# A change to a kernel

A Trainium2 kernel in raw Bass for eight cores. Each change is traced through the code before it is run; then its result is given, and at the end why.

## The inputs

The reference program's inputs, by name, type and shape, before any split over the cores:

~~~text
L0_attn_x: float32 [16, 1024, 256]
L0_attn_W_ret: float32 [256, 256]
L0_attn_b_ret: float32 [256]
L0_attn_ln1_scale: float32 [256]
L0_attn_ln1_bias: float32 [256]
L0_attn_W1: float32 [256, 1024]
L0_attn_b1: float32 [1024]
L0_attn_W2: float32 [1024, 256]
L0_attn_b2: float32 [256]
L0_attn_ln2_scale: float32 [256]
L0_attn_ln2_bias: float32 [256]
L0_ffn_W_fc: float32 [1024, 256]
L0_ffn_ln_w: float32 [1024]
L0_ffn_ln_b: float32 [1024]
L0_ffn_W_proj: float32 [256, 1024]
~~~

## The kernel

This version passes the check below. Parts that the changes do not touch are left out, as marked.

~~~python
from contextlib import ExitStack
import concourse.bass as bass
from concourse import mybir
F32 = mybir.dt.float32
F16 = mybir.dt.float16
U32 = mybir.dt.uint32
ALU = mybir.AluOpType
ACT = mybir.ActivationFunctionType
AX_X = mybir.AxisListType.X
P = 128
H = 256
F = 1024
KC = H // P
FC = F // P
TILES = 4
# ... lines 16 to 22 left out
NORM_SCALE = 2.0 ** 10
PART_SCALE = 2.0 ** 14
GATE_SCALE = 2.0 ** 6
EPS = 1e-5
COLUMNS, _next = {}, 0
for _name, _width in (("b_ret", KC), ("s1", KC), ("bias1", KC), ("b1", FC), ("ln_w", FC), ("ln_b", FC)):
    COLUMNS[_name] = (_next, _next + _width)
    _next += _width
N_COLUMNS = _next
# ... lines 32 to 46 stand in the diff
VARIANCE_AT, CENTRE_AT, OUT_AT = 1, 2, {2: (3, 4), 3: (3, 5)}
OUT_FIRST_AT = (1, 2)
PARTS_AT = 5
def preln_retention_ffn_ternary_kernel(nc, x, W_ret, W1, W2, W_fcT, W_projT, columns, b_rows, out):
    B, S, _ = x.shape
# ... lines 52 to 58 left out
    with ExitStack() as ctx:
        def sb(name, shape, dt=F32):
            return ctx.enter_context(nc.sbuf_tensor(name, shape, dt))
        def sem(name):
            return ctx.enter_context(nc.semaphore(name))
        wret_hi, wret_lo = sb("wret_hi", [P, KC, H], F16), sb("wret_lo", [P, KC, H], F16)
        w1_hi, w1_lo = sb("w1_hi", [P, KC, F], F16), sb("w1_lo", [P, KC, F], F16)
        w2_hi, w2_lo = sb("w2_hi", [P, FC, H], F16), sb("w2_lo", [P, FC, H], F16)
        qfc = sb("qfc", [P, KC, F], F16)
        qproj = sb("qproj", [P, FC, H], F16)
        wret_raw, w1_raw = sb("wret_raw", [P, KC, H]), sb("w1_raw", [P, KC, F])
        wfc_raw, wproj_raw = sb("wfc_raw", [P, KC, F]), sb("wproj_raw", [P, FC, H])
        cols = sb("cols", [P, N_COLUMNS])
        bret_half, b1_full, gate_col = sb("bret_half", [P, KC]), sb("b1_full", [P, FC]), sb("gate_col", [P, FC])
        rows = sb("rows", [P, len(ROWS), H])
        cs_row, bp_row = sb("cs_row", [P, H]), sb("bp_row", [P, H])
        def column(name):
            return cols[:, slice(*COLUMNS[name])]
        s1_row, hbias_row, b2_row, s2_row, bias2_row = (rows[:, n] for n in range(len(ROWS)))
        ident, ones = sb("ident", [P, P]), sb("ones", [P, P])
        halves = sb("halves", [P, TOK])
# ... lines 80 to 86 stand in the diff
        sq_sum, sq_all = sb("sq_sum", [P, 8]), sb("sq_all", [P, 8])
        root, pow2, ipow2, part_inv = (sb(n, [P, 8]) for n in ("root", "pow2", "ipow2", "part_inv"))
        w1_inv, w1s_total = sb("w1_inv", [P, KC]), sb("w1s_total", [P, 1])
        ret_scale, w1_scale, w2_scale, gate_back, lnb_back = (
            sb(n, [P, 1]) for n in ("ret_scale", "w1_scale", "w2_scale", "gate_back", "lnb_back"))
        lnb_scaled, rest = sb("lnb_scaled", [P, FC]), sb("rest", [P, 2 * FC])
# ... lines 93 to 106 left out
        scratch = [work[:, 4 * n:4 * n + 4].rearrange("p c n -> p (c n)") for n in range(2)]
        g_sum = [work[:, 2 * n:2 * n + 2] for n in range(2)]
        x0_of = [x0, z, x0, x0]
        x1_of = [x1[:, 0], x1[:, 1], wproj_raw[:, 0:TILES], w1_raw[:, 0].rearrange("p (t n) -> p t n", n=H)]
        x2T_second = w1_raw[:, 1].bitcast(F16).rearrange("p (h c n) -> p h c n", h=2, n=TOK)
# ... lines 112 to 114 left out
        w1_product = y[:].rearrange("p s t n -> p s (t n)")
        w2_junk = g2T_hi[:].rearrange("p c n -> p (c n)").bitcast(F32)
        VARIANCE = {"x": (NORM_SCALE ** -2, EPS * NORM_SCALE ** -2), "h": (NORM_SCALE ** -2, EPS),
                    "z": (1.0, EPS), "1": (NORM_SCALE ** -2, EPS * NORM_SCALE ** -2)}
        parts = wret_raw[:].rearrange("p c n -> p (c n)").bitcast(F16).rearrange("p (c m) -> p c m", m=P)
        part_rows = w1_raw[:, 0, 0:H]
        pick_cs, pick_bp = w1_raw[:, 0, H:H + P], w1_raw[:, 0, H + P:2 * H]
        LN = ("x", "h", "z", "1")
        bn = {n: sb(f"bn_{n}", [P, TILES, 6]) for n in LN}
        mv = {n: sb(f"mv_{n}", [P, TILES, 2]) for n in LN}
        var_eps = {n: sb(f"var_eps_{n}", [P, TILES]) for n in LN + ("g",)}
        neg_mean = {n: sb(f"neg_mean_{n}", [P, TILES]) for n in LN}
# ... lines 127 to 131 left out
        front = [ctx.enter_context(nc.psum_tensor(f"front{j}", [P, HALF], F32)) for j in range(2)]
# ... lines 133 to 136 left out
        def ring_banks(first):
            return [ring[first][:], ring[first + 1][:]]
        def transposed_to(last_x2=False):
            return [bank[:].rearrange("p t d -> p (t d)") for bank in acc] if last_x2 else [bank[:] for bank in front]
# ... lines 141 to 147 stand in the diff
        totals_ret, totals_w1, totals_w2, totals_abs = (
            sem(n) for n in ("totals_ret", "totals_w1", "totals_w2", "totals_abs"))
        dve_setup = sem("dve_setup")
        ret_scaled, w1_scaled, w2_scaled = sem("ret_scaled"), sem("w1_scaled"), sem("w2_scaled")
# ... lines 152 to 158 stand in the diff
        parts_zeroed, parts_ready, picks_ready = sem("parts_zeroed"), sem("parts_ready"), sem("picks_ready")
        part_sums, parts_copied, part_totals, ternary_rows_ready = (
            sem(n) for n in ("part_sums", "parts_copied", "part_totals", "ternary_rows_ready"))
        x_first = [sem("x_first0"), sem("x_first1")]
        x_loaded, y_stored = [sem("x_loaded0"), sem("x_loaded1")], [sem("y_stored0"), sem("y_stored1")]
        bn_done = {n: sem(f"bn_done_{n}") for n in LN}
        st_ready = {n: sem(f"st_ready_{n}") for n in LN}
        eps_added = {n: sem(f"eps_added_{n}") for n in LN + ("g",)}
        rs_done = {n: sem(f"rs_done_{n}") for n in LN + ("g",)}
        x0_ready, xbias_ready = sem("x0_ready"), sem("xbias_ready")
        x0_transposed, x0_hi, x0_lo = sem("x0_transposed"), sem("x0_hi"), sem("x0_lo")
        gates_ready, tanh_ready, scan_ready = sem("gates_ready"), sem("tanh_ready"), sem("scan_ready")
        ret_back, hs_ready = sem("ret_back"), sem("hs_ready")
        xhat_ready, hmul_done, hres_ready = sem("xhat_ready"), sem("hmul_done"), sem("hres_ready")
        xh_transposed, xh_hi, xh_lo = sem("xh_transposed"), sem("xh_hi"), sem("xh_lo")
        up1, gelu1, g1_hi, g1_lo = sem("up1"), sem("gelu1"), sem("g1_hi"), sem("g1_lo")
        down1, z_ready = sem("down1"), sem("z_ready")
        zn_done, zmul_done, z_shifted, x1_ready = (sem(n) for n in ("zn_done", "zmul_done", "z_shifted", "x1_ready"))
        x2_ready, x1b_ready, gback_ready = sem("x2_ready"), sem("x1b_ready"), sem("gback_ready")
        x2_transposed, x2_hi, x2_lo = sem("x2_transposed"), sem("x2_hi"), sem("x2_lo")
        up2, gelu2 = sem("up2"), sem("gelu2")
        g2_hi, g2_lo, squared = sem("g2_hi"), sem("g2_lo"), sem("squared")
        g_started, g_added, sq_added = sem("g_started"), sem("g_added"), sem("sq_added")
        g_totals, sq_totals, g_means, g_diff = (
            sem(n) for n in ("g_totals", "sq_totals", "g_means", "g_diff"))
        down2, centred, y_ready = sem("down2"), sem("centred"), sem("y_ready")
        x0_first = sem("x0_first")
# ... lines 186 to 190 left out
        def back_at(k):
            return BACK_SECOND_AT if k == 0 else RET_AT
# ... lines 193 to 198 left out
        def statx_at(k):
            return {0: STATX0_AT, 1: STATX1_AT}.get(k, STATX_AT)
# ... lines 201 to 211 left out
        def _(sp):
# ... lines 213 to 216 left out
            def weight(dst, src, name):
                sp.dma_start(dst, src.rearrange("(c p) d -> p c d", p=P)).then_inc(loaded[name], 16)
            for j in range(2):
                sp.dma_start(x_in[:, 0, 2 * j:2 * j + 2], tokens(x_flat, 0, 2 * j, 2)).then_inc(x_first[j], 16)
            weight(wret_raw[:], W_ret, "W_ret")
            weight(w1_raw[:], W1, "W1")
            load(1)
            weight(w2_raw, W2, "W2")
# ... lines 225 to 231 stand in the diff
                    load(k + 3)
                if runs(k - 2):
                    b = k - 2
                    step = store_tiles(b)
# ... lines 236 to 242 left out
        def _(pool):
            pool.memset(warm[:], 1.0).then_inc(constants, 1)
            pool.memset(ones[:], 1.0).then_inc(constants, 1)
            pool.memset(ident[:], 0.0).then_inc(constants, 1)
            pool.wait_ge(constants, 3)
            pool.affine_select(out=ident[:], in_=ident[:], compare_op=ALU.not_equal, fill=1.0,
                               base=0, pattern=[[-1, P]], channel_multiplier=1).then_inc(constants, 1)
# ... lines 250 to 265 stand in the diff
            def normalise(dst, src, n, done, first=0):
                for t in range(first, TILES):
                    last = pool.tensor_scalar(dst[:, t], src[:, t], neg_mean[n][:, t:t + 1],
                                              rstd[n][:, t:t + 1], ALU.add, ALU.mult)
# ... lines 270 to 287 stand in the diff
                    .then_inc(gback_ready, 1)
            def add_bias(b):
                pool.tensor_tensor(x_bias[:, b % 2], x_in[:, b % 2], over_tiles(bias2_row), ALU.add)\
                    .then_inc(xbias_ready, 1)
            def add_square(b, c):
# ... lines 293 to 296 left out
                pool.tensor_tensor(total, total, square[:, square_home(b, c)], ALU.add).then_inc(sq_added, 1)
# ... lines 298 to 300 left out
            def residual(b):
                pool.wait_ge(xhat_ready, nth(b, 1, 1))
                pool.tensor_tensor(h_res[:, b % 2], xhat[:], over_tiles(s1_row), ALU.mult).then_inc(hmul_done, 1)
                pool.wait_ge(hmul_done, nth(b, 1, 1))
                pool.tensor_tensor(h_res[:, b % 2], h_res[:, b % 2], over_tiles(hbias_row), ALU.add)\
                    .then_inc(hres_ready, 1)
            def x2_out(b):
                inverse_root("1", b)
                normalise(x2, x1_of[b], "1", x2_ready)
            def add_row(b):
# ... lines 311 to 313 left out
                pool.tensor_tensor(x1_of[b], x1_of[b], over_tiles(bp_row), ALU.add).then_inc(x1b_ready, 1)
            def pick_rows():
                pool.wait_ge(b1_ready, 1)
                for pick, base, step in ((pick_cs, P // 2 - 1, -1), (pick_bp, -P // 2, 1)):
                    pool.affine_select(out=pick, in_=ones[:], compare_op=ALU.is_ge, fill=0.0,
                                       base=base, pattern=[[0, P]], channel_multiplier=step).then_inc(picks_ready, 1)
            def z_normalised(k):
                inverse_root("z", k)
# ... lines 322 to 325 left out
            def z_to_x1(k):
                pool.wait_ge(zmul_done, k)
                pool.tensor_tensor(x1_of[k], x1_of[k], x_bias[:, k % 2], ALU.add).then_inc(x1_ready, 1)
# ... lines 329 to 363 left out
            def second_layers():
# ... lines 365 to 376 left out
                for c in range(1, squares_added(LAST) + 1):
                    add_square(LAST, c)
                    if c == 1:
                        gate_roots(2)
# ... lines 381 to 397 stand in the diff
            first_layers()
            second_layers()
        @block.scalar
        def _(act):
            act.dma_start(cols[:], columns).then_inc(loaded["cols"], 16)
            act.wait_ge(constants, 2)
            act.activation(warm_act[:], ones[:, 0:1], ACT.Gelu_apprx_tanh)
            def high_parts(b, dst, transposed, done, banks=transposed_to()):
                for m in range(KC):
                    act.wait_ge(transposed, nth(b, KC, m + 1))
                    act.activation(dst[:, m], banks[m], ACT.Copy).then_inc(done, 1)
            def gates_tanh(b):
                for m in range(KC):
# ... lines 411 to 420 stand in the diff
                raw = (wfc_raw, wproj_raw)[n]
                chunks = raw.shape[1] // 2
                flat = raw[:, half * chunks:(half + 1) * chunks].rearrange("p c d -> p (c d)")
                dst = scratch[n][:, half * F:(half + 1) * F]
                act.activation(dst, flat, ACT.Sign, bias=nthr[:, n:n + 1], scale=-1.0).then_inc(signs_done, 1)
                act.wait_ge(signs_done, 2 * n + half + 1)
                act.activation(dst, dst, ACT.Relu).then_inc(below_done[n], 1)
            def w2_high(half):
                cut = slice(half * FC // 2, (half + 1) * FC // 2)
                act.activation(w2_hi[:, cut], w2_raw[:, cut], ACT.Copy, scale=part_inv[:, S_W2:S_W2 + 1])\
                    .then_inc(w2_hi_done, 1)
            def gelu_second(b, c):
                g = ring[c % NG]
                act.wait_ge(up2, nth(b, FC, c + 1))
                act.activation(g[:], g[:], ACT.Gelu, scale=1.0 / NORM_SCALE).then_inc(gelu2, 1)
            def squares(b, c):
                if c == 0:
                    dst = g_sum[b % 2][:, 1]
                    if b >= 2:
                        act.wait_ge(sq_totals, nth(b - 2, 1, 1))
                else:
                    dst = square[:, square_home(b, c)]
                    if nth(b, FC - 1, c) > SQ:
                        act.wait_ge(sq_added, nth(b, FC - 1, c) - SQ)
                act.activation(dst, ring[c % NG][:], ACT.Square).then_inc(squared, 1)
# ... lines 446 to 449 left out
            def gelu_and_high(k, c):
# ... lines 451 to 455 left out
                act.activation(g1T_hi[:, c], g[:], ACT.Copy, scale=part_inv[:, S_GELU:S_GELU + 1])\
                    .then_inc(g1_hi, 1)
            def step(k):
                for c in range(FC):
# ... lines 460 to 465 left out
                    if k == 0 and c == TANH_SECOND_AT:
                        gates_tanh(k + 1)
                    if k == 0 and c in BELOW_AT:
                        below(*BELOW_AT[c])
# ... lines 470 to 473 left out
                for c in range(FC):
                    if k == 1:
                        second(k - 1, c)
                    if c == (XHAT_AT if k == 1 else 0) and runs(k + 1):
# ... lines 478 to 483 stand in the diff
                squares(b, c)
                if c == 0:
                    start_sum(b)
            def second_layers():
# ... lines 488 to 492 left out
            act.wait_ge(loaded["W_ret"], 16)
            act.activation(square[:, 0], wret_raw[:].rearrange("p c n -> p (c n)"), ACT.Square,
                           accum_out=sq_sum[:, S_RET:S_RET + 1]).then_inc(sums_ret, 1)
# ... lines 496 to 499 left out
            act.wait_ge(loaded["W1"], 16)
            for kc in range(KC):
                act.activation(w1_junk[:, kc], w1_raw[:, kc], ACT.Square, accum_out=w1_sq[:, kc:kc + 1])\
# ... lines 503 to 505 left out
            act.wait_ge(loaded["W2"], 16)
            act.activation(w2_junk, w2_raw.rearrange("p c n -> p (c n)"), ACT.Square,
                           accum_out=sq_sum[:, S_W2:S_W2 + 1]).then_inc(sums_w2, 1)
            high_parts(1, x0T_hi, x0_transposed, x0_hi, ring_banks(0))
            act.wait_ge(w1_scaled, 2)
# ... lines 511 to 521 stand in the diff
            second_layers()
        @block.vector
        def _(dve):
            count = [0]
            def go(instruction):
                count[0] += 1
                instruction.then_inc(dve_setup, 1)
            def settle():
                dve.wait_ge(dve_setup, count[0])
            def link(instruction):
                go(instruction)
                settle()
            def small_columns():
                dve.wait_ge(loaded["cols"], 16)
                for n, name in enumerate(("b1", "bias1", "ln_w", "ln_b")):
                    go(dve.tensor_reduce(out=small[:, n:n + 1], in_=column(name), axis=AX_X, op=ALU.max,
                                         apply_absolute_value=True))
                go(dve.tensor_tensor(s1_sq[:], column("s1"), column("s1"), ALU.mult))
                link(dve.tensor_scalar(bret_half[:], column("b_ret"), 0.5, None, ALU.mult))
                go(dve.tensor_tensor(sq_sum[:, S_B1:S_BIAS1 + 1], small[:, 0:2], small[:, 0:2], ALU.mult))
                link(dve.tensor_tensor(sq_sum[:, S_LNW:S_LNB + 1], small[:, 2:4], small[:, 2:4], ALU.mult))
            def power_roots(n, squares):
                link(dve.tensor_scalar(sq_all[:, n], squares, 2.0 ** -120, 4.0, ALU.max, ALU.mult))
                link(dve.tensor_scalar(root[:, n].bitcast(U32), sq_all[:, n].bitcast(U32), 1, 0x7F800000,
                                       ALU.logical_shift_right, ALU.bitwise_and))
                link(dve.reciprocal(ipow2[:, n], root[:, n]))
            def powers(n, done, value):
                dve.tensor_scalar(part_inv[:, n], ipow2[:, n], PART_SCALE * 2.0 ** -64, None, ALU.mult)\
                    .then_inc(done, 1)
                link(dve.tensor_scalar(pow2[:, n], root[:, n], 2.0 ** 64, None, ALU.mult))
                dve.wait_ge(done, value)
            def retention_scale():
                dve.wait_ge(totals_ret, 1)
                power_roots(slice(S_RET, S_RET + 1), ring[0][:, 0:1])
                powers(slice(S_RET, S_RET + 1), ret_scaled, 1)
                dve.tensor_scalar(ret_scale[:], pow2[:, S_RET:S_RET + 1], 0.5 / (NORM_SCALE * PART_SCALE), None,
                                  ALU.mult).then_inc(ret_scaled, 1)
            def retention_low():
                dve.wait_ge(wret_hi_done, 1)
                dve.scalar_tensor_tensor(wret_lo[:], wret_raw[:], part_inv[:, S_RET:S_RET + 1], wret_hi[:],
                                         ALU.mult, ALU.subtract).then_inc(wret_lo_done, 1)
            def w1_squares():
                dve.wait_ge(sums_w1, KC)
                link(dve.tensor_tensor(w1s_sq[:], w1_sq[:], s1_sq[:], ALU.mult))
                for n, src in ((S_W1, w1s_sq), (S_W1_RAW, w1_sq)):
                    dve.tensor_reduce(out=sq_sum[:, n:n + 1], in_=src[:], axis=AX_X, op=ALU.add)\
                        .then_inc(squares_w1, 1)
            def w1_root():
                dve.wait_ge(totals_w1, 1)
                power_roots(slice(S_W1, S_W1 + 1), ring[2][:, 0:1])
            def w1_scales():
                powers(slice(S_W1, S_W1 + 1), w1_scaled, 1)
                dve.tensor_scalar(w1_inv[:], column("s1"), part_inv[:, S_W1:S_W1 + 1], None, ALU.mult)\
                    .then_inc(w1_scaled, 1)
                link(dve.tensor_scalar(w1_scale[:], pow2[:, S_W1:S_W1 + 1], 1.0 / (NORM_SCALE * PART_SCALE), None,
                                       ALU.mult))
            def hidden_sums():
                go(dve.tensor_copy(sq_all[:, S_W1_RAW:S_BIAS1 + 1], ring[2][:, 1:4]))
# ... lines 580 to 585 stand in the diff
                link(dve.tensor_tensor(gelu_sq, gelu_sq, sq_all[:, S_BIAS1:S_BIAS1 + 1], ALU.mult))
                link(dve.tensor_scalar(gelu_sq, gelu_sq, float(KC), sq_all[:, S_B1:S_B1 + 1], ALU.mult, ALU.add))
# ... lines 588 to 594 stand in the diff
                dve.tensor_scalar(thr[:], abs_sums_all, 0.5 / (H * F), 0.5e-6, ALU.mult, ALU.add)\
# ... lines 596 to 619 stand in the diff
                flat, flat_dst = (t[:, cut].rearrange("p c d -> p (c d)") for t in (raw, dst))
                dve.wait_ge(below_done[n], half + 1)
# ... lines 622 to 629 stand in the diff
                settle()
                for src, at, left in sources:
                    go(dve.tensor_tensor(left, src[:], parts[:, :, at], ALU.subtract))
                settle()
                for _, at, left in sources:
                    go(dve.tensor_copy(parts[:, :, at + 1], left))
                settle()
                for _, at, left in sources:
                    dve.tensor_tensor(parts[:, :, at + 2], left, parts[:, :, at + 1], ALU.subtract)\
                        .then_inc(parts_ready, 1)
            def copy_parts():
                dve.wait_ge(part_sums, 1)
                dve.tensor_copy(part_rows, front[0][:, 0:H]).then_inc(parts_copied, 1)
            def ternary_rows():
                dve.wait_ge(part_totals, 1)
# ... lines 645 to 652 stand in the diff
                for t in range(TILES):
                    last = dve.bn_aggr(mv[n][:, t], bn[n][:, t])
                last.then_inc(st_ready[n], 1)
            def moments(n, src):
                for t in range(TILES):
                    last = dve.bn_stats(bn[n][:, t], src[:, t])
                last.then_inc(bn_done[n], 1)
# ... lines 660 to 669 left out
            def normalise(b, dst, src, n, done, tiles=TILES):
                dve.wait_ge(rs_done[n], nth(b, 1, 1))
                for t in range(tiles):
                    last = dve.tensor_scalar(dst[:, t], src[:, t], mv[n][:, t, 0:1],
                                             rstd[n][:, t:t + 1], ALU.subtract, ALU.mult)
                last.then_inc(done, 1)
            def low_parts(b, dst_hi, dst_lo, hi_done, lo_done, banks=transposed_to()):
                for m in range(KC):
                    dve.wait_ge(hi_done, nth(b, KC, m + 1))
                    dve.tensor_tensor(dst_lo[:, m], banks[m], dst_hi[:, m], ALU.subtract).then_inc(lo_done, 1)
            def scan(b, chunks=range(KC)):
                for m in chunks:
                    dve.wait_ge(tanh_ready, nth(b, KC, m + 1))
                    dve.tensor_tensor_scan(ret[:, b % 2, m], halves[:], front[m][:],
                                           -2.0 if b % 2 == 0 else ret[:, 0, m, TOK - 1:TOK],
                                           ALU.mult, ALU.add).then_inc(scan_ready, 1)
            def residual_in(b):
                for j in range(2):
                    dve.wait_ge(ret_back, nth(b, 2, j + 1))
                    dve.scalar_tensor_tensor(hs[:, 2 * j:2 * j + 2].rearrange("p t d -> p (t d)"),
                                             front[j][:], NORM_SCALE / 4,
                                             x0_of[b][:, 2 * j:2 * j + 2].rearrange("p t d -> p (t d)"),
                                             ALU.mult, ALU.add).then_inc(hs_ready, 1)
                dve.wait_ge(hs_ready, nth(b, 2, 2))
                statistics("h", b, hs)
            def gate_means(b):
                dve.wait_ge(g_totals, nth(b, 1, 1))
                total = totals_of(b, 0)
                dve.tensor_scalar(neg_mean_g[:], total, -1.0 / F, None, ALU.mult).then_inc(g_means, 1)
# ... lines 699 to 706 left out
            def centre(b):
                dve.wait_ge(g_means, nth(b, 2, 2))
                dve.wait_ge(down2, nth(b, 1, 1))
                for t in range(TILES):
                    product = acc_of(b)[t // 2][:, t % 2]
                    last = dve.scalar_tensor_tensor(y[:, 0, t] if b == 0 else product, cs_row[:],
                                                    neg_mean_g[:, t:t + 1], product, ALU.mult, ALU.add)
                last.then_inc(centred, 1)
            def finish_out(b, j):
# ... lines 716 to 720 left out
                for t in (2 * j, 2 * j + 1):
                    src = y[:, 0, t] if b == 0 else acc_of(b)[t // 2][:, t % 2]
                    dve.scalar_tensor_tensor(y[:, b % 2, t], src, g_back[:, t:t + 1],
                                             x1_of[b][:, t], ALU.mult, ALU.add).then_inc(y_ready, 1)
            def add_gates(b, c):
# ... lines 726 to 731 left out
                dve.tensor_tensor(total, ring[c % NG][:], total, ALU.add).then_inc(g_added, 1)
            def low_gates(b, c):
# ... lines 734 to 737 left out
                dve.scalar_tensor_tensor(g2T_lo[:, c], ring[c % NG][:], gate_col[:, c:c + 1],
                                         g2T_hi[:, c], ALU.mult, ALU.subtract).then_inc(g2_lo, 1)
# ... lines 740 to 752 left out
            def first_normalised(k):
                x1_k = x1_of[k]
                dve.wait_ge(st_ready["z"], nth(k, 1, 1))
                for t in range(TILES):
                    last = dve.scalar_tensor_tensor(x1_k[:, t], z[:, t], mv["z"][:, t, 0:1], s2_row,
                                                    ALU.subtract, ALU.mult)
                last.then_inc(z_shifted, 1)
# ... lines 760 to 762 left out
                for t in range(TILES):
                    last = dve.scalar_tensor_tensor(x1_k[:, t], x1_k[:, t], rstd["z"][:, t:t + 1],
                                                    x_bias[:, k % 2, t], ALU.mult, ALU.add)
                last.then_inc(x1_ready, 1)
# ... lines 767 to 793 left out
            def step(k):
# ... lines 795 to 798 left out
                for c in range(FC):
                    if runs(k):
                        dve.wait_ge(g1_hi, nth(k, FC, c + 1))
                        dve.scalar_tensor_tensor(g1T_lo[:, c], ring[c % NG][:], part_inv[:, S_GELU:S_GELU + 1],
                                                 g1T_hi[:, c], ALU.mult, ALU.subtract).then_inc(g1_lo, 1)
# ... lines 804 to 844 left out
            for j in range(2):
                dve.wait_ge(x_first[j], 16)
                for t in (2 * j, 2 * j + 1):
                    last = dve.bn_stats(bn["x"][:, t], x_in[:, 0, t])
            last.then_inc(bn_done["x"], 1)
# ... lines 850 to 857 left out
            scan(0)
            w1_root()
            w1_scales()
            residual_in(0)
# ... lines 862 to 867 stand in the diff
            for k in range(BLOCKS):
                step(k)
            second_layers()
        @block.tensor
        def _(pe):
# ... lines 873 to 875 left out
            def transposes(src, done, banks=transposed_to()):
                for m in range(KC):
                    for t in range(TILES):
                        last = pe.transpose(banks[m][:, t * P:(t + 1) * P], src[:, t, m * P:(m + 1) * P], ident[:])
                    last.then_inc(done, 1)
            def over_partitions(dst, src, done):
                pe.matmul(dst, ones[:], src, start=True, stop=True).then_inc(done, 1)
            def bias_products(c0, c1):
                for c in range(c0, c1):
                    for kc in range(KC):
                        last = pe.matmul(b1_sums[:, c:c + 1], w1_raw[:, kc, c * P:(c + 1) * P],
                                         column("bias1")[:, kc:kc + 1], start=(kc == 0), stop=(kc == KC - 1))
                if c1 == FC:
                    last.then_inc(b1_products, 1)
            def products(dst, parts, first=True, last=True, **kw):
                for n, (lhsT, rhs) in enumerate(parts):
                    mm = pe.matmul(dst, lhsT, rhs, start=first and n == 0, stop=last and n == len(parts) - 1, **kw)
                return mm
            def gates(b):
                for m in range(KC):
                    for kc in range(KC):
                        if m == 0:
                            pe.wait_ge(x0_lo, nth(b, KC, kc + 1))
                        mm = products(front[m][:], ((wret_hi[:, kc, m * P:(m + 1) * P], x0T_hi[:, kc]),
                                                    (wret_hi[:, kc, m * P:(m + 1) * P], x0T_lo[:, kc]),
                                                    (wret_lo[:, kc, m * P:(m + 1) * P], x0T_hi[:, kc])),
                                      first=kc == 0, last=kc == KC - 1)
# ... lines 903 to 916 left out
                    pe.wait_ge(g_added, nth(b, FC - 1, c))
                pe.wait_ge(squared, nth(b, FC, c + 1))
                pe.wait_ge(g2_lo, nth(b, FC, c + 1))
            def up_first(k, c):
# ... lines 921 to 928 stand in the diff
                        if k == 0:
                            pe.wait_ge(w1_lo_done, kc + 1)
                    products(ring[c % NG][:], ((w1_hi[:, kc, cols_c], xhT_hi[:, kc]),
                                               (w1_lo[:, kc, cols_c], xhT_hi[:, kc])), first=kc == 0, last=False)
                for kc in range(KC):
                    if c == 0:
                        pe.wait_ge(xh_lo, nth(k, KC, kc + 1))
                    mm = products(ring[c % NG][:], ((w1_hi[:, kc, cols_c], xhT_lo[:, kc]),),
                                  first=False, last=kc == KC - 1)
                mm.then_inc(up1, 1)
            def down_first(k, c):
                pe.wait_ge(g1_lo, nth(k, FC, c + 1))
                for t in range(TILES):
                    toks = slice(t * P, (t + 1) * P)
                    mm = products(acc[t // 2][:, t % 2], ((g1T_hi[:, c, toks], w2_hi[:, c]),
                                                          (g1T_hi[:, c, toks], w2_lo[:, c]),
                                                          (g1T_lo[:, c, toks], w2_hi[:, c])),
                                  first=c == 0 and t % 2 == 0, last=c == FC - 1, skip_group_check=True)
                    if c == FC - 1 and t % 2:
                        mm.then_inc(down1, 1)
            def up_second(b, c):
# ... lines 950 to 953 left out
                if b == 0 and c == 0:
                    pe.wait_ge(ternary_done, 4)
                products(ring[c % NG][:], [
                    (qfc[:, kc, c * P:(c + 1) * P], part[:, kc])
                    for kc in range(KC) for part in x2T[b % 2]]).then_inc(up2, 1)
            def totals(b, n):
# ... lines 960 to 967 left out
                for t in range(TILES):
                    for j, part in enumerate(parts_of):
                        last = pe.matmul(totals_of(b, n)[:, t:t + 1], part[:, t * P:(t + 1) * P], ones[:, 0:1],
                                         start=(j == 0), stop=(j == len(parts_of) - 1))
                last.then_inc((g_totals, sq_totals)[n], 1)
            def down_second(b, c):
                pe.wait_ge(g2_lo, nth(b, FC, c + 1))
                for t in range(TILES):
                    toks = slice(t * P, (t + 1) * P)
                    mm = products(acc_of(b)[t // 2][:, t % 2], ((g2T_hi[:, c, toks], qproj[:, c]),
                                                          (g2T_lo[:, c, toks], qproj[:, c])),
                                  first=c == 0 and t % 2 == 0, last=c == FC - 1, skip_group_check=True)
                if c == FC - 1:
                    mm.then_inc(down2, 1)
            def part_products():
                pe.wait_ge(xh_lo, nth(2, KC, KC))
                pe.wait_ge(parts_ready, 2)
                for c in range(FC):
                    last = pe.matmul(front[0][:, 0:H], parts[:, c], qproj[:, c], start=(c == 0), stop=(c == FC - 1))
                last.then_inc(part_sums, 1)
# ... lines 988 to 992 left out
                    .then_inc(part_totals, 1)
            def starts_early(k):
                return k == 2
            def step(k):
# ... lines 997 to 1005 stand in the diff
                        if k == 0 and c == LAG:
                            pe.wait_ge(b1_ready, 1)
                            pe.wait_ge(abs_read, 1)
                        if k == 0 and (c - LAG) % (FC // 2) == 0:
# ... lines 1010 to 1028 left out
                    if k == 0 and c == FC + LAG - 1:
                        pe.wait_ge(xhat_ready, nth(1, 1, 1))
                        transposes(xhat, xh_transposed)
                    if k == 2 and c == FC + LAG - 2:
                        pe.wait_ge(x2_lo, nth(1, KC, KC))
                        pe.wait_ge(xhat_ready, nth(3, 1, 1))
# ... lines 1035 to 1041 left out
                if k == 1:
                    for c in range(early(k), FC + LAG2):
# ... lines 1044 to 1052 left out
                        if c == XHAT_AT:
                            pe.wait_ge(xhat_ready, nth(k + 1, 1, 1))
# ... lines 1055 to 1094 left out
            over_partitions(ring[0][:, 0:1], sq_sum[:, S_RET:S_RET + 1], totals_ret)
# ... lines 1096 to 1100 left out
            pe.wait_ge(wret_lo_done, 1)
            gates(0)
            pe.wait_ge(squares_w1, 2)
            over_partitions(ring[2][:, 0:4], sq_sum[:, S_W1:S_BIAS1 + 1], totals_w1)
            pe.wait_ge(loaded["W1"], 16)
            pe.wait_ge(loaded["cols"], 16)
            bias_products(0, BIAS_FIRST)
# ... lines 1108 to 1123 stand in the diff
CORES = 8
AS_THEY_ARE = ("L0_attn_W_ret", "L0_attn_W1", "L0_attn_W2")
TRANSPOSED = ("L0_ffn_W_fc", "L0_ffn_W_proj")
AS_COLUMNS = ("L0_attn_b_ret", "L0_attn_ln1_scale", "L0_attn_ln1_bias", "L0_attn_b1", "L0_ffn_ln_w", "L0_ffn_ln_b")
AS_ROWS = ("L0_attn_ln1_scale", "L0_attn_ln1_bias", "L0_attn_b2", "L0_attn_ln2_scale", "L0_attn_ln2_bias")
def kernel(**inputs):
# ... lines 1130 to 1138 left out
    shared["rows"] = np.concatenate([np.asarray(inputs[name]) for name in AS_ROWS])
# ... lines 1140 to 1147 left out
~~~

## The check

Each version is built for the chip and then run in the instruction-level simulator with its race detector on. The run must end, and the outputs must be finite and agree with the reference within bounds. A version can fail by a data race, a semaphore race, a deadlock, NaN or inf, wrong values, a read of memory that it has not written, or a refusal by the build. The simulator fills memory that was never written with NaN and refuses most reads of bytes that still belong to an earlier tile.

## Change 1, to the kernel above

~~~diff
--- before.py
+++ after.py
@@ -32,15 +32,16 @@
 ROWS = ("s1", "bias1", "b2", "s2", "bias2")
 S_RET, S_W1, S_W1_RAW, S_B1, S_BIAS1, S_W2, S_LNW, S_LNB = range(8)
 S_GELU = S_W1_RAW
+W1_FIRST = slice(0, F // 4)
+W1_REST = (slice(F // 4, F // 2), slice(F // 2, F))
 X0T_AT, GATES_AT, STAT1_AT, RET_AT, X2T_AT = 1, 3, 2, 5, 6
 STATX_AT = 2
 XHAT_AT = 2
-TANH_SECOND_AT, SCAN_SECOND_AT, BACK_SECOND_AT, STATX0_AT = 1, 1, 3, 6
-ABS_TOTALS_AT = 1
+TANH_SECOND_AT, SCAN_SECOND_AT, BACK_SECOND_AT, STATX0_AT = 1, 1, 3, 7
 X1_FIRST_AT, STAT1_FIRST_AT, STATX1_AT, X2T_FIRST_AT = 1, 2, 7, 7
 STAT1_LATE_AT = 5
 BIAS_FIRST = 2
-BELOW_AT = {2: (0, 0), 3: (0, 1), 5: (1, 0), 6: (1, 1)}
+BELOW_AT = {3: (0, 0), 4: (0, 1), 5: (1, 0), 6: (1, 1)}
 BY_VECTOR = 3
 STATZ_FIRST_AT, STATZ_LAST_AT, STAT1_LAST_AT = 1, 0, 3
 X2T_SECOND_AT = {1: 3, 2: 6}
@@ -80,7 +81,7 @@
         expo = sb("expo", [P, TILES])
         warm = sb("warm", [P, TOK], F16)
         warm_act = sb("warm_act", [P, 1])
-        abs_sum = sb("abs_sum", [P, 2])
+        abs_sum = sb("abs_sum", [P, 3])
         thr, nthr = sb("thr", [P, 2]), sb("nthr", [P, 2])
         small = sb("small", [P, 4])
         s1_sq, w1_sq, w1s_sq = sb("s1_sq", [P, KC]), sb("w1_sq", [P, KC]), sb("w1s_sq", [P, KC])
@@ -141,7 +142,7 @@
         def totals_of(b, n):
             return (acc[n][:, 0] if b == LAST - 1 else front[n])[:, 0:TILES]
         b1_sums, w2_sums, abs_sums_all = acc[1][:, 0, 0:FC], acc[1][:, 0, FC:FC + 3], acc[0][:, 0, 0:2]
-        loaded = {n: sem(f"loaded_{n}") for n in ("W_ret", "W1", "W2", "W_fc", "W_proj", "cols", "rows")}
+        loaded = {n: sem(f"loaded_{n}") for n in ("W_ret", "W1", "W2", "W_fc", "W_proj0", "W_proj1", "cols", "rows")}
         constants = sem("constants")
         sums_ret, sums_w1, sums_w2, sums_abs = (sem(n) for n in ("sums_ret", "sums_w1", "sums_w2", "sums_abs"))
         squares_w1 = sem("squares_w1")
@@ -152,7 +153,8 @@
         b1_products, b1_ready = sem("b1_products"), sem("b1_ready")
         wret_hi_done, w1_hi_done, w2_hi_done = sem("wret_hi_done"), sem("w1_hi_done"), sem("w2_hi_done")
         wret_lo_done, w1_lo_done, w2_lo_done = sem("wret_lo_done"), sem("w1_lo_done"), sem("w2_lo_done")
-        w1_product_done = sem("w1_product_done")
+        w1_product_done, w1_lo_rest = sem("w1_product_done"), sem("w1_lo_rest")
+        scales_done = sem("scales_done")
         rows_ready, abs_read, ternary_done = sem("rows_ready"), sem("abs_read"), sem("ternary_done")
         nthr_ready, signs_done = sem("nthr_ready"), sem("signs_done")
         below_done = [sem("below_done0"), sem("below_done1")]
@@ -225,7 +227,9 @@
             weight(wfc_raw[:], W_fcT, "W_fc")
             sp.dma_start(rows[:].rearrange("p n d -> p (n d)"), b_rows.partition_broadcast(P))\
                 .then_inc(loaded["rows"], 16)
-            weight(wproj_raw[:], W_projT, "W_proj")
+            for half in range(2):
+                weight(wproj_raw[:, half * FC // 2:(half + 1) * FC // 2],
+                       W_projT[half * F // 2:(half + 1) * F // 2, :], f"W_proj{half}")
             for k in range(-1, BLOCKS + 2):
                 if runs(k + 3) and runs(k + 1):
                     sp.wait_ge(xbias_ready, nth(k + 1, 1, 1))
@@ -250,16 +254,17 @@
             pool.memset(expo[:], -0.5).then_inc(constants, 1)
             pool.memset(halves[:], 0.5).then_inc(constants, 1)
             pool.wait_ge(constants, 6)
-            def inverse_root(n, b):
+            def inverse_root(n, b, negated=True):
                 if n == "g":
                     pool.wait_ge(g_diff, nth(b, 1, 1))
                     pool.tensor_scalar(var_eps[n][:], mean_sq[:], EPS, EPS, ALU.add, ALU.max)\
                         .then_inc(eps_added[n], 1)
                 else:
                     pool.wait_ge(st_ready[n], nth(b, 1, 1))
-                    pool.tensor_scalar(var_eps[n][:], mv[n][:, :, 1], *VARIANCE[n], ALU.mult, ALU.add)
-                    pool.tensor_scalar(neg_mean[n][:], mv[n][:, :, 0], -1.0, None, ALU.mult)\
-                        .then_inc(eps_added[n], 1)
+                    last = pool.tensor_scalar(var_eps[n][:], mv[n][:, :, 1], *VARIANCE[n], ALU.mult, ALU.add)
+                    if negated:
+                        last = pool.tensor_scalar(neg_mean[n][:], mv[n][:, :, 0], -1.0, None, ALU.mult)
+                    last.then_inc(eps_added[n], 1)
                 pool.wait_ge(eps_added[n], nth(b, 1, 1))
                 pool.tensor_tensor(rstd[n][:], var_eps[n][:], expo[:], ALU.pow).then_inc(rs_done[n], 1)
                 pool.wait_ge(rs_done[n], nth(b, 1, 1))
@@ -270,18 +275,32 @@
                 last.then_inc(done, 1)
             def over_tiles(row):
                 return row[:, None, :].to_broadcast([P, TILES, H])
-            def w1_scaled_half(half):
-                cut = slice(half * F // 2, (half + 1) * F // 2)
-                for kc in range(KC):
-                    pool.tensor_scalar(w1_product[:, kc, cut], w1_raw[:, kc, cut], w1_inv[:, kc:kc + 1], None,
-                                       ALU.mult).then_inc(w1_product_done, 1)
-            def w1_low(half):
-                cut = slice(half * F // 2, (half + 1) * F // 2)
-                pool.wait_ge(w1_product_done, KC * (half + 1))
+            def w1_scaled_part(part, kc):
+                pool.tensor_scalar(w1_product[:, kc, W1_REST[part]], w1_raw[:, kc, W1_REST[part]],
+                                   w1_inv[:, kc:kc + 1], None, ALU.mult).then_inc(w1_product_done, 1)
+            def w1_low(part):
+                cut = W1_REST[part]
+                pool.wait_ge(w1_product_done, KC * (part + 1))
                 for kc in range(KC):
                     pool.wait_ge(w1_hi_done, kc + 1)
                     pool.tensor_tensor(w1_lo[:, kc, cut], w1_product[:, kc, cut], w1_hi[:, kc, cut], ALU.subtract)\
-                        .then_inc(w1_lo_done, 1)
+                        .then_inc(w1_lo_rest, 1)
+            def output_scales():
+                pool.wait_ge(b1_ready, 1)
+                pool.wait_ge(loaded["cols"], 16)
+                pool.tensor_scalar(w2_scale[:], pow2[:, S_W2:S_W2 + 1], pow2[:, S_GELU:S_GELU + 1],
+                                   PART_SCALE ** -2, ALU.mult, ALU.mult).then_inc(scales_done, 1)
+                pool.tensor_scalar(gate_back[:], pow2[:, S_LNW:S_LNW + 1], 1.0 / GATE_SCALE, None, ALU.mult)\
+                    .then_inc(scales_done, 1)
+                pool.tensor_scalar(lnb_back[:], pow2[:, S_LNB:S_LNB + 1], 1.0 / GATE_SCALE, None, ALU.mult)\
+                    .then_inc(scales_done, 1)
+                for dst, name, at in ((gate_col, "ln_w", S_LNW), (lnb_scaled, "ln_b", S_LNB)):
+                    pool.tensor_scalar(dst[:], column(name), ipow2[:, at:at + 1], GATE_SCALE * 2.0 ** -64,
+                                       ALU.mult, ALU.mult).then_inc(scales_done, 1)
+            def bias_rows():
+                pool.wait_ge(loaded["rows"], 16)
+                pool.tensor_scalar(s1_row, s1_row, 1.0 / NORM_SCALE, None, ALU.mult).then_inc(rows_ready, 1)
+                pool.tensor_tensor(hbias_row, hbias_row, b2_row, ALU.add).then_inc(rows_ready, 1)
             def gate_roots(b):
                 inverse_root("g", b)
                 pool.tensor_scalar(g_back[:], rstd["g"][:], gate_back[:, 0:1], None, ALU.mult)\
@@ -381,17 +400,21 @@
                 gate_roots(LAST)
             inverse_root("x", 0)
             normalise(x0, x_in[:, 0], "x", x0_ready, BY_VECTOR)
+            pool.wait_ge(wret_lo_done, 1)
+            pool.memset(parts, 0.0).then_inc(parts_zeroed, 1)
             next_x(1)
             pool.wait_ge(w1_scaled, 2)
             pool.wait_ge(sums_w1, KC)
-            w1_scaled_half(0)
-            inverse_root("h", 0)
-            pool.wait_ge(xhat_ready, 1)
+            for kc in range(KC):
+                w1_scaled_part(0, kc)
+            w1_scaled_part(1, 0)
+            inverse_root("h", 0, negated=False)
+            pool.wait_ge(b1_ready, 1)
             w1_low(0)
-            w1_scaled_half(1)
+            w1_scaled_part(1, 1)
             w1_low(1)
-            pool.wait_ge(ternary_done, 2)
-            pool.wait_ge(loaded["rows"], 16)
+            output_scales()
+            bias_rows()
             add_bias(0)
             pool.wait_ge(rows_ready, 2)
             residual(0)
@@ -411,10 +434,15 @@
                     act.wait_ge(gates_ready, nth(b, KC, m + 1))
                     act.activation(front[m][:], front[m][:], ACT.Tanh, bias=bret_half[:, m:m + 1],
                                    scale=ret_scale[:, 0:1]).then_inc(tanh_ready, 1)
-            def abs_sums(n):
-                act.wait_ge(loaded[("W_fc", "W_proj")[n]], 16)
-                act.activation(scratch[n], (wfc_raw, wproj_raw)[n][:].rearrange("p c d -> p (c d)"), ACT.Abs,
-                               accum_out=abs_sum[:, n:n + 1]).then_inc(sums_abs, 1)
+            def abs_sums():
+                act.wait_ge(loaded["W_fc"], 16)
+                act.activation(scratch[0], wfc_raw[:].rearrange("p c d -> p (c d)"), ACT.Abs,
+                               accum_out=abs_sum[:, 0:1]).then_inc(sums_abs, 1)
+                for half in range(2):
+                    act.wait_ge(loaded[f"W_proj{half}"], 16)
+                    act.activation(scratch[1][:, half * F:(half + 1) * F],
+                                   wproj_raw[:, half * FC // 2:(half + 1) * FC // 2].rearrange("p c d -> p (c d)"),
+                                   ACT.Abs, accum_out=abs_sum[:, 1 + half:2 + half]).then_inc(sums_abs, 1)
             def below(n, half):
                 if (n, half) == (0, 0):
                     act.wait_ge(nthr_ready, 1)
@@ -478,6 +506,8 @@
                         high_parts(k + 1, xhT_hi, xh_transposed, xh_hi)
             def second(b, c):
                 gelu_second(b, c)
+                if b == 0 and c == 0:
+                    act.wait_ge(scales_done, 5)
                 act.wait_ge(gelu2, nth(b, FC, c + 1))
                 act.activation(g2T_hi[:, c], ring[c % NG][:], ACT.Copy, scale=gate_col[:, c:c + 1])\
                     .then_inc(g2_hi, 1)
@@ -511,11 +541,10 @@
             for kc in range(KC):
                 act.activation(w1_hi[:, kc], w1_raw[:, kc], ACT.Copy, scale=w1_inv[:, kc:kc + 1])\
                     .then_inc(w1_hi_done, 1)
-            abs_sums(0)
+            abs_sums()
             high_parts(0, xhT_hi, xh_transposed, xh_hi, ring_banks(2))
             act.wait_ge(w2_scaled, 1)
             w2_high(0)
-            abs_sums(1)
             act.wait_ge(b1_ready, 1)
             for k in range(BLOCKS):
                 step(k)
@@ -580,6 +609,7 @@
                 go(dve.tensor_copy(w1s_total[:], ring[2][:, 0:1]))
             def hidden_scales():
                 dve.wait_ge(totals_w2, 1)
+                dve.wait_ge(b1_products, 1)
                 gelu_sq = sq_all[:, S_GELU:S_GELU + 1]
                 settle()
                 go(dve.tensor_copy(sq_all[:, S_W2:S_LNB + 1], w2_sums))
@@ -588,7 +618,6 @@
                 link(dve.scalar_tensor_tensor(gelu_sq, w1s_total[:], float(H), gelu_sq, ALU.mult, ALU.add))
                 power_roots(slice(S_GELU, S_LNB + 1), sq_all[:, S_GELU:S_LNB + 1])
                 powers(slice(S_GELU, S_LNB + 1), w2_scaled, 1)
-                dve.wait_ge(b1_products, 1)
                 dve.tensor_tensor(b1_full[:], b1_sums, column("b1"), ALU.add).then_inc(b1_ready, 1)
             def thresholds():
                 dve.wait_ge(totals_abs, 1)
@@ -596,24 +625,16 @@
                     .then_inc(abs_read, 1)
                 dve.wait_ge(abs_read, 1)
                 dve.tensor_scalar(nthr[:], thr[:], -1.0, None, ALU.mult).then_inc(nthr_ready, 1)
-            def w2_scales():
-                go(dve.tensor_scalar(gate_back[:], pow2[:, S_LNW:S_LNW + 1], 1.0 / GATE_SCALE, None, ALU.mult))
-                go(dve.tensor_scalar(lnb_back[:], pow2[:, S_LNB:S_LNB + 1], 1.0 / GATE_SCALE, None, ALU.mult))
-                go(dve.tensor_scalar(gate_col[:], column("ln_w"), ipow2[:, S_LNW:S_LNW + 1],
-                                     GATE_SCALE * 2.0 ** -64, ALU.mult, ALU.mult))
-                go(dve.tensor_scalar(lnb_scaled[:], column("ln_b"), ipow2[:, S_LNB:S_LNB + 1],
-                                     GATE_SCALE * 2.0 ** -64, ALU.mult, ALU.mult))
-                link(dve.tensor_scalar(w2_scale[:], pow2[:, S_W2:S_W2 + 1], pow2[:, S_GELU:S_GELU + 1],
-                                       PART_SCALE ** -2, ALU.mult, ALU.mult))
+            def w1_low():
+                for kc in range(KC):
+                    dve.wait_ge(w1_hi_done, kc + 1)
+                    dve.scalar_tensor_tensor(w1_lo[:, kc, W1_FIRST], w1_raw[:, kc, W1_FIRST], w1_inv[:, kc:kc + 1],
+                                             w1_hi[:, kc, W1_FIRST], ALU.mult, ALU.subtract).then_inc(w1_lo_done, 1)
             def w2_low(half):
                 dve.wait_ge(w2_hi_done, half + 1)
                 cut = slice(half * FC // 2, (half + 1) * FC // 2)
                 dve.scalar_tensor_tensor(w2_lo[:, cut], w2_raw[:, cut], part_inv[:, S_W2:S_W2 + 1], w2_hi[:, cut],
                                          ALU.mult, ALU.subtract).then_inc(w2_lo_done, 1)
-            def bias_rows():
-                dve.wait_ge(loaded["rows"], 16)
-                dve.tensor_scalar(s1_row, s1_row, 1.0 / NORM_SCALE, None, ALU.mult).then_inc(rows_ready, 1)
-                dve.tensor_tensor(hbias_row, hbias_row, b2_row, ALU.add).then_inc(rows_ready, 1)
             def ternary(n, half):
                 raw, dst = ((wfc_raw, qfc), (wproj_raw, qproj))[n]
                 cut = slice(half * raw.shape[1] // 2, (half + 1) * raw.shape[1] // 2)
@@ -622,8 +643,8 @@
                 dve.scalar_tensor_tensor(flat_dst, flat, thr[:, n:n + 1], scratch[n][:, half * F:(half + 1) * F],
                                          ALU.is_gt, ALU.subtract).then_inc(ternary_done, 1)
             def three_parts():
-                dve.memset(parts, 0.0).then_inc(parts_zeroed, 1)
                 dve.wait_ge(parts_zeroed, 1)
+                dve.wait_ge(scales_done, 5)
                 sources = [(src, n * P // 2, rest[:, n * FC:(n + 1) * FC]) for n, src in enumerate((gate_col, lnb_scaled))]
                 for src, at, _ in sources:
                     go(dve.tensor_copy(parts[:, :, at], src[:]))
@@ -645,8 +666,8 @@
                 dve.tensor_copy(cs_row[:], front[1][:, 0:H]).then_inc(ternary_rows_ready, 1)
                 dve.tensor_scalar(bp_row[:], front[1][:, H:2 * H], lnb_back[:, 0:1], None, ALU.mult)\
                     .then_inc(ternary_rows_ready, 1)
-            setup_parts = {(0, 0): [thresholds, w2_scales, lambda: w2_low(1), bias_rows], (0, 1): [three_parts],
-                           (0, 2): [lambda: ternary(0, 0)], (0, 3): [lambda: ternary(0, 1)],
+            setup_parts = {(0, 0): [thresholds], (0, 2): [lambda: w2_low(1)], (0, 4): [three_parts],
+                           (0, 5): [lambda: ternary(0, 0)], (0, 6): [lambda: ternary(0, 1)],
                            (1, 4): [lambda: ternary(1, 0)], (1, 6): [lambda: ternary(1, 1)]}
             def aggregate(n, b):
                 dve.wait_ge(bn_done[n], nth(b, 1, 1))
@@ -862,6 +883,7 @@
             low_parts(1, x0T_hi, x0T_lo, x0_hi, x0_lo, ring_banks(0))
             hidden_sums()
             normalise(0, xhat, hs, "h", xhat_ready)
+            w1_low()
             hidden_scales()
             low_parts(0, xhT_hi, xhT_lo, xh_hi, xh_lo, ring_banks(2))
             w2_low(0)
@@ -921,8 +943,9 @@
                 cols_c = slice(c * P, (c + 1) * P)
                 if c < NG and k == 2:
                     gates_read(k - 2, c + NG)
-                if k == 0 and c == FC // 2:
-                    pe.wait_ge(w1_lo_done, 2 * KC)
+                for part in range(2):
+                    if k == 0 and c == W1_REST[part].start // P:
+                        pe.wait_ge(w1_lo_rest, KC * (part + 1))
                 for kc in range(KC):
                     if c == 0:
                         pe.wait_ge(xh_hi, nth(k, KC, kc + 1))
@@ -997,9 +1020,6 @@
                 for c in range(FC + LAG):
                     if c < FC and runs(k) and not (c < EARLY1 and starts_early(k)):
                         up_first(k, c)
-                    if k == 0 and c == ABS_TOTALS_AT:
-                        pe.wait_ge(sums_abs, 2)
-                        over_partitions(abs_sums_all, abs_sum[:], totals_abs)
                     if c >= LAG and runs(k):
                         if c == LAG and k == 2:
                             pe.wait_ge(centred, nth(k - 2, 1, 1))
@@ -1108,16 +1128,20 @@
             retention_back(0)
             pe.wait_ge(x0_ready, 2)
             transposes(x0_of[1], x0_transposed, ring_banks(0))
+            pe.wait_ge(sums_w2, 1)
+            over_partitions(w2_sums, sq_sum[:, S_W2:S_LNB + 1], totals_w2)
             for c in range(BIAS_FIRST, FC, 3):
                 keep_warm(WARM_RET)
                 bias_products(c, c + 3)
-            pe.wait_ge(sums_w2, 1)
-            over_partitions(w2_sums, sq_sum[:, S_W2:S_LNB + 1], totals_w2)
             keep_warm(WARM_SUMS)
             gates(1)
             pe.wait_ge(xhat_ready, 1)
             transposes(xhat, xh_transposed, ring_banks(2))
             keep_warm(WARM_XHAT)
+            pe.wait_ge(sums_abs, 3)
+            pe.matmul(abs_sums_all[:, 0:1], ones[:], abs_sum[:, 0:1], start=True, stop=True)
+            pe.matmul(abs_sums_all[:, 1:2], ones[:], abs_sum[:, 1:2], start=True, stop=False)
+            pe.matmul(abs_sums_all[:, 1:2], ones[:], abs_sum[:, 2:3], start=False, stop=True).then_inc(totals_abs, 1)
             for k in range(BLOCKS):
                 step(k)
             second_layers()
~~~

### Trace

1. Hunks in diff order.
- Constants: `W1_FIRST` 0:256, `W1_REST` 256:512 and 512:1024; `STATX0_AT` 7; `BELOW_AT` 3 to 6; `ABS_TOTALS_AT` gone.
- `abs_sum` gains a third column. `W_proj` splits into two load semaphores; `w1_lo_rest` and `scales_done` are new.
- SP loads `wproj_raw` in halves.
- Pool: `inverse_root` gains `negated`; new `w1_scaled_part`, `output_scales`, `bias_rows`; `w1_low` is rewritten; it zeroes `parts`; the waits on `xhat_ready` and `ternary_done` go.
- ACT: all three abs sums run early; `second` waits `scales_done`.
- DVE: `b1_products` wait moves up; `w1_low` for 256 columns; `w2_scales` and `bias_rows` leave; `setup_parts` is rescheduled.
- PE: waits on `w1_lo_rest`; w2 totals go ahead of the later bias products; abs totals come before `step(0)`.

2. W_proj halves. `half * FC // 2` gives chunks 0:4 and 4:8, and `half * F // 2` gives rows 0:512 and 512:1024, four chunks of 128. Each half is 4*256 = 1024 values, equal to `scratch[1][:, half * F:(half + 1) * F]`. Each transfer has its own semaphore, so a wait of 16 means that half landed. ACT waits on each before reading that half, and the ternary reads on DVE come behind `below_done`, which ACT raises later.

3. Abs totals. `sums_abs` receives 1 + 2 = 3 increments and PE waits 3. Column 0 is a closed group. Column 1 starts, which clears bits over the bank but not data, then adds `abs_sum[:, 2:3]` with start=False, where its bit is set. Column 0 keeps its value, as the Trainium skill's PSUM page says of `first_mm`. Column 1 holds both halves, so `thr` is right. Could PE write acc[0] again while DVE reads? `pe.wait_ge(abs_read, 1)` at `c == LAG` still precedes the first down product, and the increment sits on the reading instruction. Closed.

4. Can the early abs sums block? ACT waits only for DMAs there, then goes to `high_parts(0, ...)`. PE has issued the xhat transposes before its `sums_abs` wait. DVE meets `thresholds` at (0, 0), after those matmuls were issued. ACT `below(0, 0)` at c = 3 needs `nthr_ready` from (0, 0). DVE ternary at c = 5 and 6 needs `below_done[0]` 1 and 2 from ACT c = 3 and 4. No cycle.

5. w2 totals moved. `w2_sums` is acc[1] columns 8:11, the same bank as `b1_sums`. PE now writes bias columns 2 to 7 after raising `totals_w2`. Would DVE read `w2_sums` during those writes, a bank collision? `hidden_scales` now has `dve.wait_ge(b1_products, 1)` before the copy. The loop `range(2, 8, 3)` gives 2 and 5, and 5 + 3 = 8 = FC raises it. Later starts clear only bits, and each bias column is its own finished group, so `w2_sums` keeps its data. Its sources are ready: `sums_w2` covers S_W2, and `small_columns` settled the others before `squares_w1`, for which PE already waited.

6. Cycle through `b1_products`? PE needs `x0_ready` 2 from Pool, then `sums_w2` from ACT, whose W2 square precedes its `high_parts(1, ...)`. Bias products follow without needing xhat. DVE needs `rs_done["h"]`, issued by Pool before its `b1_ready` wait. Then DVE `w1_low` needs `w1_hi_done`, raised by ACT after `w1_scaled`. The chain ends.

7. W1 low part. DVE fills columns 0:256 of both kc, `w1_lo_done` 1 and 2; PE waits kc+1 at c = 0. Those columns serve c = 0 and 1. At c = 2 PE waits `w1_lo_rest` >= 2, at c = 4 >= 4, matching columns 256:512 and 512:1024. Pool increments `w1_product_done` to 1, 2, then 3 by `w1_scaled_part(1, 0)`, then waits 2. Can 2 be met by the wrong ones? All increments come from Pool; the GPSIMD page says each core takes instruction N+1 after its share of N and completion needs all cores, so the third cannot precede the second. The second part waits 4. Values: product minus hi, as the DVE form computes.

8. `w1_inv` on DVE as a pointer scalar: a fresh same-engine value could be stale. `dve.wait_ge(w1_hi_done, kc + 1)` comes after ACT waited `w1_scaled` 2, so it has landed. `w1_raw` is later overwritten by `pick_rows`, behind `b1_ready`, which a later DVE instruction raises; VectorE is a strict FIFO, so the `w1_low` read is over. Pool's own late read of `w1_raw[:, 1, 512:]` precedes PE c = 4 through `w1_lo_rest`, long before `x2T_second` is filled.

9. `parts` memset on Pool. The memory is `wret_raw`. Readers are ACT (square, high part) and DVE `retention_low`; `wret_lo_done` follows all, since DVE waited `wret_hi_done`. 512 fp32 is 1024 fp16 = 8*128. `three_parts` waits `parts_zeroed`. Pool's x tiles for block 0 are issued before the wait, so `gates(0)` is not held by it. Closed.

10. `negated=False` leaves `neg_mean["h"]` unwritten for block 0. That block is normalised by DVE with `mv[n][:, t, 0:1]`. `eps_added` still gets one increment, on the last instruction issued.

11. Scales on Pool. `b1_ready` follows the linked writes of `pow2` and `ipow2`. Five increments: 3 + 2. ACT's first `gate_col` use waits 5; DVE waits 5 in `three_parts` at (0, 4), before the block's z, so `w2_scale`, `lnb_back` and `gate_col` are covered. Pool itself never waits `scales_done`, yet reads `gate_back` in `gate_roots`. That read follows `g_diff` from DVE, which comes after `three_parts` in DVE's queue. Ordered. The operands are SBUF and fp32, legal for Pool.

12. Bias rows. Pool waits `loaded["rows"]`, changes `s1_row` and `hbias_row`, then waits `rows_ready` 2 before `residual(0)`. DVE lost its own wait on `loaded["rows"]`, yet `first_normalised` reads `s2_row`. Its z takes in `h_res`, which Pool writes behind that wait; DVE's wait for `hres_ready` is in lines left out, but the sum needs it. Likely closed.

13. Removed `pool.wait_ge(ternary_done, 2)`. Afterwards Pool writes `x_bias` and `h_res`. Do they share bytes with `wfc_raw` or `scratch[0]`, both now read until DVE c = 6? Their definitions are in lines left out. The printed views of raw weights name x1, x2T and parts only, not these. Nothing printed shows a clash, though this stays the weakest point. The removed `xhat_ready` wait is replaced by `b1_ready`, which is later on DVE.

14. `w2_low(1)` at (0, 2) precedes DVE's g1_lo for chunk 4, which the second half of down products needs. `STATX0_AT` 7 is still below FC = 8. The space growth is a few bytes, and three semaphores are added.

15. Weighing. No printed line fails. The riskiest new access is DVE's read of `w2_sums` in a bank PE still fills, closed by the moved `b1_products` wait. The remaining risk is a data race through unseen aliasing of `x_bias` or `h_res`. The forecast is a pass.

Verdict before the run: it passes the check (chance of passing: 80 in 100).

### Result

The version passed the check.

## Why change 1 passed

A near version failed with a data race:

~~~text
PsumBankConflict: PSUM bank conflict (core 0): DVE READ(acc1) and the earlier PE WRITE(acc1) both use PSUM bank 1, partitions 0-31, and nothing orders them: the earlier instruction is PE instruction #62 and engine DVE is only synchronized with PE instructions through #46.
Prior Instruction I-1627 :  PE Matmult out=[dt.float32@acc1_set+7:[[512, 128], [1, 1]]] in=[dt.float32@cols_set+5:[[30, 128], [1, 1]], dt.float32@w1_raw_set+1920:[[2048, 128], [1, 128]]] start_tensor_calc=False stop_tensor_calc=True tile_size=(128, 128) tile_position=(0, 0)  update:S[b1_products]++1
[cut]
~~~

From that version to this one:

~~~diff
--- before.py
+++ after.py
@@ -610,4 +610,5 @@
             def hidden_scales():
                 dve.wait_ge(totals_w2, 1)
+                dve.wait_ge(b1_products, 1)
                 gelu_sq = sq_all[:, S_GELU:S_GELU + 1]
                 settle()
@@ -618,5 +619,4 @@
                 power_roots(slice(S_GELU, S_LNB + 1), sq_all[:, S_GELU:S_LNB + 1])
                 powers(slice(S_GELU, S_LNB + 1), w2_scaled, 1)
-                dve.wait_ge(b1_products, 1)
                 dve.tensor_tensor(b1_full[:], b1_sums, column("b1"), ALU.add).then_inc(b1_ready, 1)
             def thresholds():
~~~

The riskiest place is `acc[1]`. PE now issues `over_partitions(w2_sums, ...)`, which raises `totals_w2`, and only afterwards the bias products for columns 2 to 7, all in the bank that also holds `w2_sums`, `acc[1][:, 0, FC:FC + 3]`. So `totals_w2` alone no longer says that PE has finished with that bank. The moved `dve.wait_ge(b1_products, 1)` now stands before DVE's `tensor_copy(sq_all[:, S_W2:S_LNB + 1], w2_sums)`; the last bias product, at c = 7, raises it, and the skill's TensorE page has matmuls complete in program order.

The near version kept that wait just before the `b1_full` add, behind the copy. Its message names a DVE READ of acc1 against the PE Matmult on `acc1_set+7`, which updates `b1_products`, with DVE synchronized only through #46 while the write is #62. The copy of `w2_sums` is the read: it is the only acc1 read between the two positions of the wait, and moving the wait is the whole difference between the versions.

The deciding rule is that two engines must not touch one PSUM bank and quadrant unordered, even at different columns; the skill's PSUM page and the message agree. Before the change the totals were issued after the bias products, so `totals_w2` covered both.

The trace in hindsight. The forecast was right, and step 5 decided it: it named the `w2_sums` read, the bank shared with `b1_sums` and the moved wait. The counts hold: bias chunks start at 2 and 5, and 5 + 3 = 8 = FC; `sums_abs` reaches 3; `w1_lo_rest` is waited at 2 and 4; `scales_done` reaches 5. No step's conclusion is false, but step 13's list of views is short: `part_rows`, `pick_cs` and `pick_bp` are printed views of `w1_raw` too, and like the others they are neither `x_bias` nor `h_res`. Steps 12 and 13 rested on left-out lines, namely the wait for `hres_ready` and the homes of `x_bias` and `h_res`; step 8's ordering for `x2T_second` does too. The pass shows no clash there in the simulator; a chip was not run.

To carry over. When a PSUM result is moved ahead of other matmuls into the same bank, check that its reader on another engine waits for the last of those matmuls, not only for the semaphore of its own result, or that those matmuls wait for that reader, as the down products wait for `abs_read` here.
